# A change to a kernel

A Trainium2 kernel in raw Bass. Each change is traced through the code before it is run; then its result is given, and at the end why.

## The inputs

From the reference program:

~~~python
kernel_name = 'mk_decoder_postln_d1_seqx_r4_f02ba1'
~~~

The reference program's inputs, by name, type and shape:

~~~text
x: float32 [16, 256, 256]
ctx_1024: float32 [16, 256, 256]
itok_BxSx2_0_63: int32 [16, 256, 2]
L0_attn_qkv_weight: float32 [768, 256]
L0_attn_proj_weight: float32 [256, 256]
L0_attn_proj_bias: float32 [256]
L0_xattn_Wq: float32 [256, 256]
L0_xattn_Wk: float32 [256, 256]
L0_xattn_Wv: float32 [256, 256]
L0_xattn_Wo: float32 [256, 256]
L0_xattn_bo: float32 [256]
L0_ffn_U1: float32 [256, 64]
L0_ffn_V1: float32 [64, 1024]
L0_ffn_b1: float32 [1024]
L0_ffn_U2: float32 [1024, 64]
L0_ffn_V2: float32 [64, 256]
L0_ffn_b2: float32 [256]
~~~

## The kernel

This version passes the check below. Parts that the changes do not touch are left out, as marked.

~~~python
from contextlib import ExitStack
import numpy as np
import concourse.bass as bass
from concourse import mybir
F32 = mybir.dt.float32
F32R = mybir.dt.float32r
F16 = mybir.dt.float16
I32 = mybir.dt.int32
U32 = mybir.dt.uint32
ALU = mybir.AluOpType
ACT = mybir.ActivationFunctionType
AX = mybir.AxisListType
P = 128
B, T, C = 16, 256, 256
TT = T // P
CC = C // P
# ... lines 17 to 22 left out
NB = 3
# ... lines 24 to 44 left out
def wait(eng, sem, value):
    if not isinstance(value, int) or value > 0:
        eng.wait_ge(sem, value)
def build(nc, a):
    ctx = ExitStack()
    with ctx:
# ... lines 51 to 79 left out
        cos_t, sin_t = (tables[:, i * B * T // 2:(i + 1) * B * T // 2].bitcast(F16) for i in range(2))
# ... lines 81 to 103 left out
        y1 = sb("y1", [P, TT, C])
# ... lines 105 to 107 left out
        mr1 = sb("mr1", [P, TT])
        nm1 = sb("nm1", [P, TT])
        nm2 = sb("nm2", [P, TT])
        rs1 = sb("rs1", [P, TT])
        x1_tm = sb("x1_tm", [P, TT, C])
        x1b = sb("x1b", [P, NB, TT, C])
        x1_fm = parts("x1_fm", [P, CC, T])
        k16 = sb("k16", [P, CC, T], F16)
        q16 = sb("q16", [P, CC, T], F16)
        rot, k_rot = sb("rot", [P, CC, T], F16), sb("k_rot", [P, CC, T], F16)
        q_cos, k_cos = sb("q_cos", [P, CC, T], F16), sb("k_cos", [P, CC, T], F16)
        q_sin, k_sin = sb("q_sin", [P, CC, T], F16), sb("k_sin", [P, CC, T], F16)
# ... lines 120 to 151 left out
        FR = [pb(f"FR{i}", [P, 512]) for i in range(2)]
        BK = [pb(f"BK{i}", [P, 512]) for i in range(2)]
# ... lines 154 to 164 left out
        s_k_placed = [[sem(f"s_k_placed{i}_{e}") for e in range(2)] for i in range(NB)]
        s_k_const = sem("s_k_const")
        s_q_placed = [sem(f"s_q_placed{i}") for i in range(NB)]
# ... lines 168 to 174 left out
        s_x_hi, s_xs, s_c_hi, s_cs = map(sem, ("s_x_hi", "s_xs", "s_c_hi", "s_cs"))
# ... lines 176 to 181 left out
        s_q1_mm, s_kv1_mm, s_k2_mm, s_v2_mm, s_vk_mm, s_lin_mm = map(
            sem, ("s_q1_mm", "s_kv1_mm", "s_k2_mm", "s_v2_mm", "s_vk_mm", "s_lin_mm"))
# ... lines 184 to 187 left out
        s_q1_ev, s_kv1_ev, s_k2_ev, s_v2_ev, s_vk_ev, s_lin_ev = map(
            sem, ("s_q1_ev", "s_kv1_ev", "s_k2_ev", "s_v2_ev", "s_vk_ev", "s_lin_ev"))
        s_lint_ev, s_proj_ev, s_x1t_ev, s_q2_ev = map(sem, ("s_lint_ev", "s_proj_ev", "s_x1t_ev", "s_q2_ev"))
# ... lines 191 to 195 left out
        s_q_part, s_k_part = sem("s_q_part"), sem("s_k_part")
# ... lines 197 to 205 left out
        s_mr1 = sem("s_mr1")
        s_xb, s_x1, s_x1b, s_x2, s_x2b, s_y = map(sem, ("s_xb", "s_x1", "s_x1b", "s_x2", "s_x2b", "s_y"))
        s_apart = sem("s_apart")
        def wait_apart(eng, sem, value):
            wait(eng, sem, value)
            eng.sem_inc(s_apart, 1)
        N_W_REST = 5
        N_K_DMA, N_Q_DMA = 4, 2
        def on(i):
            return 0 <= i < B
        LAST = B - 1
# ... lines 217 to 227 left out
        N_DVE_LO = 6
        SA, SB = SC
# ... lines 230 to 235 stand in the diff
                wait(sp, s_xs, m - 1)
                sp.dma_start(x_fm[:, m % 2], a["x_fm"][m]).then_inc(s_x_fm[m % 2], 16)
            def load_x_tm(m):
                wait(sp, s_proj_ev, m - 1)
                sp.dma_start(x_tm[:, m % 2], a["x_tm"][m]).then_inc(s_x_tm[m % 2], 16)
            def load_c(m):
                wait(sp, s_cs, m - 1)
                sp.dma_start(c_fm[:, m % 2], a["c_fm"][m]).then_inc(s_c_fm[m % 2], 16)
            def place_k(n):
                sp.wait_ge(s_k_rope, n + 1)
                wait(sp, s_s2_mm, NQ * (n - 2))
                for e in range(2):
                    for s in range(2):
                        for f in range(2):
                            src, dst = PR * (e + 2 * s) + D2 * f, TR * s + D2 * f
                            sp.dma_start(
                                k_blk[n % NB][dst:dst + D2].rearrange("p (c e) f t -> p c e f t", e=2)[:, :, e, f],
                                k_rope[src:src + D2]).then_inc(s_k_placed[n % NB][e], 16)
            def place_q(n):
                sp.wait_ge(s_q_rope, n + 1)
                grp = q_grp[n % NB][:].rearrange("p (c e) t -> p e c t", e=2)
                for s in range(2):
                    src, dst = TR * s + PR, TR * s
                    sp.dma_start(grp[dst:dst + PR, 1], grp[src:src + PR, 0]).then_inc(s_q_placed[n % NB], 16)
            def stage_in(k, dst, name):
                sp.dma_start(dst, a[name]).then_inc(s_stage[k], 16)
            for c in range(2):
                sp.dma_start(pos[64 * c:64 * c + 64], a["pos"][c].unsqueeze(0).broadcast_to([4, B, T])
# ... lines 264 to 276 left out
            sp.wait_ge(s_k_zeros, NB)
# ... lines 278 to 292 left out
            def tables_in(lo, hi, done):
                for i, dst in enumerate((cos_t, sin_t)):
                    sp.dma_start(dst[:, lo:hi], a["rope"][i].rearrange("c h f n -> (c h f) n")[:, lo:hi].unsqueeze(0)
                                 .broadcast_to([8, D2, hi - lo])).then_inc(done, 16)
# ... lines 297 to 302 left out
            sp.dma_start(b_o2[:], a["b_o2"].unsqueeze(0).broadcast_to([P, C])).then_inc(s_b_o2, 16)
# ... lines 304 to 311 left out
            place_q(0)
# ... lines 313 to 318 left out
            sp.dma_start(b_ff2[:], a["b_ff2"].unsqueeze(0).broadcast_to([P, C])).then_inc(s_b_ff2, 16)
            tables_of_pair(0)
            load_x_tm(3)
            place_q(1)
            for b in range(B):
                if on(b + 4):
                    load_x_fm(b + 4)
                if on(b + 3):
# ... lines 327 to 336 stand in the diff
                    load_x_tm(b + 4)
            def fetch(i, h):
# ... lines 339 to 349 left out
            sp.wait_ge(s_proj_ev, B)
# ... lines 351 to 355 left out
            for h in range(2):
                sp.wait_ge(s_x2_out[h], 16 * (B // 2))
# ... lines 358 to 363 left out
        def _(pool):
            def split_in(m, src, dst, loaded, used, s_hi, s_lo):
                pool.wait_ge(loaded[m % 2], 16 * (m // 2 + 1))
                for done, count in used:
                    wait(pool, done, count)
                hi, lo, x = flat(dst[0][:]), flat(dst[1][:]), flat(src[:, m % 2])
                pool.tensor_scalar(hi, x, 1.0, 0.0, ALU.mult, ALU.add).then_inc(s_hi, 1)
                pool.wait_ge(s_hi, m + 1)
                pool.tensor_tensor(lo, x, hi.bitcast(F32), ALU.subtract).then_inc(s_lo, 1)
            def split_x(m):
                split_in(m, x_fm, xs_fm, s_x_fm, ((s_kv1_mm, 2 * m), (s_q1_mm, m)), s_x_hi, s_xs)
            def split_c(m):
                split_in(m, c_fm, cs_fm, s_c_fm, ((s_v2_mm, m), (s_k2_mm, m)), s_c_hi, s_cs)
            def residual_bias(m):
                pool.wait_ge(s_x_tm[m % 2], 16 * (m // 2 + 1))
                if m == 0:
# ... lines 380 to 406 stand in the diff
                                   ALU.add).then_inc(s_q_rope, 1)
            def att_scale(p):
                pool.wait_ge(s_rden2, p + 1)
                out = flat(lin_tm[:]).rearrange("p (q b u d) -> p q b u d", q=2, b=T // HP, u=2)
                for half in range(2):
                    part = slice(2 * half, 2 * half + 2)
                    pool.tensor_tensor(out[:, :, :, half], o_tok[:, part, :, 0:D2],
                                       rden2[:, part].unsqueeze(3).broadcast_to([P, 2, T // HP, D2]), ALU.mult
                                       ).then_inc(s_att_ev, 1)
            def att_lo(p):
                pool.wait_ge(s_att_hi, p + 1)
                pool.wait_ge(s_att_raw, p + 1)
                pool.tensor_tensor(flat(att_fm[1][:]), flat(att_raw[:]), flat(att_fm[0][:]).bitcast(F32), ALU.subtract
                                   ).then_inc(s_attt_ev, 1)
            def rstd1(n):
                if n == 0:
                    pool.wait_ge(s_half, 1)
                pool.wait_ge(s_ve1, 2 * n + 2)
                pool.tensor_tensor(rs1[:], ve1[:], minus_half[:], ALU.pow).then_inc(s_rs1, 1)
                pool.wait_ge(s_rs1, n + 1)
                pool.tensor_tensor(mr1[:], nm1[:], rs1[:], ALU.mult).then_inc(s_mr1, 1)
            def residual2(n):
                pool.wait_ge(s_x1, 2 * n + 2)
                if n == 0:
                    pool.wait_ge(s_b_o2, 16)
                wait(pool, s_wo_ev, n - 2)
                pool.tensor_tensor(x1b[:, n % NB], x1_tm[:], b_o2[:].unsqueeze(1).broadcast_to([P, TT, C]),
                                   ALU.add).then_inc(s_x1b, 1)
            def norm2(q):
# ... lines 436 to 438 left out
                wait(pool, s_x2t_mm, q)
                for t in range(TT):
                    pool.tensor_scalar(x2_tm[:, t], y2[:, t], nm2[:, t:t + 1], rs2[:, t:t + 1],
                                       ALU.add, ALU.mult).then_inc(s_x2, 1)
            def keep_x2(q):
# ... lines 444 to 446 left out
                wait(pool, s_x2_out[q % 2], 16 * (q // 2))
                pool.tensor_tensor(x2b[:, q % 2], x2_tm[:],
# ... lines 449 to 474 stand in the diff
            pool.memset(kv1_tm[:], 1.0).then_inc(s_ones, 1)
            for i in range(NB):
                pool.memset(k_blk[i][:].bitcast(F32), 0.0).then_inc(s_k_zeros, 1)
            for i in range(NB):
                pool.memset(v_aug[i][:], 1.0).then_inc(s_v_ones, 1)
            split_x(0)
# ... lines 481 to 486 left out
            split_x(1)
            residual_bias(0)
            split_c(1)
            weights_lo(Q2, s_qo_lo)
            rstd1(0)
            split_x(2)
# ... lines 493 to 498 stand in the diff
            weights_lo(O2, s_qo_lo)
            split_x(3)
            residual2(1)
            weights_lo(V1, s_ff_lo)
            weights_lo(DD2, s_ff_lo)
            residual_bias(2)
# ... lines 505 to 507 left out
            att_scale(LAST - 1)
            att_lo(LAST - 1)
            keep_x2(LAST - 2)
            att_scale(LAST)
            norm2(LAST - 1)
            att_lo(LAST)
# ... lines 514 to 516 left out
            def norm3(i):
                for h in range(2):
# ... lines 519 to 523 left out
                    for t in range(TT):
                        pool.tensor_scalar(y_out[:, h, t], y3[:, h, t], nm3[:, h, t:t + 1], rs3[:, h, t:t + 1],
                                           ALU.add, ALU.mult).then_inc(s_y, 1)
# ... lines 527 to 530 left out
        def _(act):
# ... lines 532 to 536 left out
            act.dma_start(b_p1[:], a["b_p1"].unsqueeze(0).broadcast_to([P, C])).then_inc(s_b_p1, 16)
# ... lines 538 to 546 left out
            act.activation(tab[:, 2], red[:, 0], ACT.Sin, scale=-1.0).then_inc(s_tab, 1)
            act.wait_ge(s_ones, 1)
            def ev_q1(m):
                act.wait_ge(s_q1_mm, m + 1)
                act.activation(q1_fm[:].rearrange("p c t -> p (c t)"), BK[0][:], ACT.Relu).then_inc(s_q1_ev, 1)
            def ev_kv1(m, t, src):
                act.wait_ge(s_kv1_mm, 2 * m + t + 1)
                act.activation(kv1_tm[:, t, :, 0:P], src[:].rearrange("p (c e) -> p c e", e=P),
                               ACT.Relu).then_inc(s_kv1_ev, 1)
            def ev_v2(n, src=BK[0]):
                if n == 0:
                    act.wait_ge(s_v_ones, NB)
                act.wait_ge(s_v2_mm, n + 1)
                act.activation(v_aug[n % NB][:, :, :, 0:D2],
                               src[:].rearrange("p (t h d) -> p t h d", t=TT, h=H2),
                               ACT.Copy).then_inc(s_v2_ev, 1)
            def ev_k2(n, src=FR[0]):
                act.wait_ge(s_k2_mm, n + 1)
                wait(act, s_k_rope, n)
                act.activation(flat(k16[:]), src[:], ACT.Copy).then_inc(s_k2_ev, 1)
            def ev_q2(n, src=FR[0]):
                act.wait_ge(s_q2_mm, n + 1)
                wait(act, s_q_rope, n)
                act.activation(flat(q16[:]), src[:], ACT.Copy).then_inc(s_q2_ev, 1)
            def ev_shift(b):
                act.wait_ge(s_shift_mm, b + 1)
                act.activation(q_grp[b % NB][TR + PR:P], shift_t16[TR + PR:P].unsqueeze(1).broadcast_to([PR, HC, T]),
                               ACT.Copy).then_inc(s_shift_ev, 1)
# ... lines 575 to 586 stand in the diff
                act.activation(flat(att_fm[0][:]), flat(att_raw[:]), ACT.Copy).then_inc(s_att_hi, 1)
            def ev_x1(n, src=FR[0]):
                act.wait_ge(s_x1t_mm, n + 1)
                act.activation(flat(x1_fm[0][:]), src[:], ACT.Copy).then_inc(s_x1_hi, 1)
            def ev_x2t(q):
                act.wait_ge(s_x2t_mm, q + 1)
                act.activation(x2_fm[:].rearrange("p c t -> p (c t)"), FR[1][:], ACT.Copy).then_inc(s_x2t_ev, 1)
            def ev_p(q):
                act.wait_ge(s_p_mm, q + 1)
                wait(act, s_p_ev, q)
                act.activation(p_hi[R:P], FR[1][R:P, 0:T], ACT.Copy).then_inc(s_p_hi, 1)
                act.activation(p_fm[0:R, q * T:(q + 1) * T], FR[1][0:R, 0:T], ACT.Copy).then_inc(s_p_hi, 1)
            def exp_chunk(b, j):
                if b == 0 and j == 0:
                    act.wait_ge(s_tab_out, 16 * 8)
                    act.wait_ge(s_w_lo, N_DVE_LO)
                    act.wait_ge(s_qo_lo, 2)
                    act.wait_ge(s_ff_lo, 2)
                act.wait_ge(s_s2_mm, NQ * b + j + 1)
                wait(act, s_pv_mm, NQ * b + j - 3)
                act.activation(probs[:, j % 4], (SC[j % 2] if b == LAST else SB)[:], ACT.Exp, scale=SCALE).then_inc(s_exp, 1)
            def step(b):
# ... lines 609 to 653 stand in the diff
            weights_hi(P1)
            ev_k2(0, SA0)
            ev_v2(0, SA1)
            weights_hi(Q2)
            ev_kv1(1, 0, SB0)
# ... lines 659 to 665 stand in the diff
            ev_q2(0, SB1)
            weights_hi(O2)
            ev_lint(1)
            act.preload_act_table(ACT.Exp)
            ev_kv1(2, 0, BK[1])
# ... lines 671 to 677 stand in the diff
            ev_lint(2, FR[1])
            def last_step():
                exp_chunk(LAST - 1, 7)
                ev_shift(LAST)
                exp_chunk(LAST, 0)
                exp_chunk(LAST, 1)
                ev_x2t(LAST - 2)
                exp_chunk(LAST, 2)
                exp_chunk(LAST, 3)
                ev_p(LAST - 2)
                exp_chunk(LAST, 4)
                ev_att(LAST - 1)
                exp_chunk(LAST, 5)
                exp_chunk(LAST, 6)
                exp_chunk(LAST, 7)
# ... lines 693 to 697 left out
            def gelu(i, f):
# ... lines 699 to 701 left out
                act.activation(gel[:, f], SC[f % 4 // 2][:].rearrange("p h t -> p (h t)")[
                    :, FB * (f % 2):FB * (f % 2) + FB], ACT.Gelu_apprx_tanh,
                    bias=b_ff1[:, f:f + 1]).then_inc(s_gelu, 1)
# ... lines 705 to 707 left out
            act.wait_ge(s_pv_mm, NQ * B - 2)
            for f in range(4):
                gelu(0, f)
            act.wait_ge(s_pv_mm, NQ * B)
# ... lines 712 to 732 left out
        def _(dve):
# ... lines 734 to 739 left out
            dve.tensor_scalar(ang[:], ang[:], freq[:, 0:1], None, ALU.mult).then_inc(s_ang, 1)
            dve.wait_ge(s_ang, 2)
            for k, quarter in enumerate((0.0, 0.25)):
                ins = dve.tensor_scalar(turns[:, k], ang[:], 1.0 / TWO_PI, quarter, ALU.mult, ALU.add)
# ... lines 744 to 747 left out
            dve.scalar_tensor_tensor(red[:], turns[:], -PI_A, ang[:].unsqueeze(1).broadcast_to([P, 2, T]),
                                     ALU.mult, ALU.add).then_inc(s_ang, 1)
            dve.wait_ge(s_ang, 5)
            dve.scalar_tensor_tensor(red[:], turns[:], -PI_B, red[:], ALU.mult, ALU.add).then_inc(s_ang, 1)
# ... lines 752 to 757 left out
            dve.scalar_tensor_tensor(red[:], turns[:], -PI_C, red[:], ALU.mult, ALU.add).then_inc(s_ang, 1)
# ... lines 759 to 768 left out
            def vk(n, src=FR[1]):
                dve.wait_ge(s_vk_mm, n + 1)
                dve.tensor_tensor(vk_sb[:], src[:, 0:CC * VW].rearrange("p (c e) -> p c e", c=CC),
# ... lines 772 to 779 stand in the diff
                dve.wait_ge(s_lin_den, 3 * n + 3)
                for t in range(TT):
                    for c in range(CC):
                        ins = dve.tensor_tensor(
                            lin_tm[:, t, c * P:(c + 1) * P].rearrange("p (h e) -> p h e", h=G1),
                            den[t][:, c, 0:P].rearrange("p (h e) -> p h e", h=G1),
                            rden1[:, t, c].unsqueeze(2).broadcast_to([P, G1, D1]), ALU.mult)
                    ins.then_inc(s_lin_ev, 1)
# ... lines 788 to 790 left out
            def k_halves(n):
                dve.wait_ge(s_k2_ev, n + 1)
                turn_halves(k_rot, k16, s_k_rot)
            def rope_k_first():
                cos, sin = (t[:, 0:T].unsqueeze(1).broadcast_to([P, CC, T]) for t in (cos_t, sin_t))
                dve.wait_ge(s_tab_first, 32)
                dve.tensor_tensor(k_cos[:], k16[:], cos, ALU.mult).then_inc(s_k_part, 1)
                dve.wait_ge(s_k_rot, 1)
                dve.tensor_tensor(k_sin[:], k_rot[:], sin, ALU.mult).then_inc(s_k_part, 1)
                dve.wait_ge(s_k_part, 2)
                dve.tensor_tensor(k_rope[:], k_cos[:], k_sin[:], ALU.add).then_inc(s_k_rope, 1)
            def q_halves(n):
                dve.wait_ge(s_q2_ev, n + 1)
                turn_halves(rot, q16, s_q_rot)
            def rope_q(n):
                q_halves(n)
                if n == 0:
                    dve.wait_ge(s_q_zeros, NB)
                cos, sin = (t[:, n * T:(n + 1) * T].unsqueeze(1).broadcast_to([P, CC, T]) for t in (cos_t, sin_t))
                dve.tensor_tensor(q_cos[:], q16[:], cos, ALU.mult).then_inc(s_q_part, 1)
                dve.wait_ge(s_q_rot, n + 1)
                dve.tensor_tensor(q_sin[:], rot[:], sin, ALU.mult).then_inc(s_q_part, 1)
            def rope_q_sum(n):
                wait(dve, s_s2_mm, NQ * (n - 2))
                dve.wait_ge(s_q_part, 2 * n + 2)
# ... lines 816 to 821 left out
            def add1(n, src=FR[1]):
                dve.wait_ge(s_proj_mm, n + 1)
                dve.wait_ge(s_xb, n + 1)
                wait(dve, s_x1, 2 * n)
                dve.tensor_tensor(y1[:], src[:].rearrange("p (t c) -> p t c", t=TT), x_tm[:, n % 2], ALU.add
                                  ).then_inc(s_proj_ev, 1)
# ... lines 828 to 835 left out
            def stats1(n):
                stats(y1, (s_proj_ev, n + 1), st1, s_st1, mv1, s_mv1, 2 * n)
                dve.tensor_scalar(ve1[:], mv1[:, :, 1], LN_EPS, None, ALU.add).then_inc(s_ve1, 1)
                dve.tensor_scalar(nm1[:], mv1[:, :, 0], -1.0, None, ALU.mult).then_inc(s_ve1, 1)
# ... lines 840 to 843 left out
            def ev_p(p):
                dve.wait_ge(s_p_hi, 2 * p + 2)
                dve.tensor_tensor(p_fm[R:P, p * T:(p + 1) * T], FR[1][R:P, 0:T], p_hi[R:P].bitcast(F32),
                                  ALU.subtract).then_inc(s_p_ev, 1)
            def row_max(b, c, src=SA):
                t, q = c % TT, S1_GROUPS[c // TT]
                dve.wait_ge(s_s1_mm, NQ * b + c + 1)
                dve.tensor_reduce(nmax[:, t, :, 2 * q:2 * q + 2], src[:].rearrange("p (s f) t -> p s f t", s=2),
                                  AX.X, ALU.max, negate=True).then_inc(s_max, 1)
            def shift(b):
                dve.wait_ge(s_max, NQ * b + NQ)
                dve.tensor_scalar(nmax_c[:], nmax[:], MAX_CLAMP, -MAX_CLAMP, ALU.min, ALU.max).then_inc(s_shift_part, 1)
                dve.wait_ge(s_shift_part, 2 * b + 1)
                src = nmax_c[:].rearrange("p t u h -> p (t u) h")
                out = shift16[:].rearrange("p t (u z h) -> p (t u) z h", u=2, z=NQ)
                dve.tensor_scalar(out[:, :, 6], src, 1.0 / MAX_UNIT, None, ALU.mult).then_inc(s_shift_part, 1)
                dve.wait_ge(s_shift_part, 2 * b + 2)
                dve.scalar_tensor_tensor(out[:, :, 7], out[:, :, 6], -MAX_UNIT, src,
                                         ALU.mult, ALU.add).then_inc(s_shift, 1)
            def ev_shift(b):
                dve.wait_ge(s_shift_mm, b + 1)
                dve.tensor_copy(q_grp[b % NB][PR:2 * PR], shift_t16[PR:2 * PR].unsqueeze(1).broadcast_to([PR, HC, T])
                                ).then_inc(s_shift_ev, 1)
            def turn_pv(b, half):
                dve.wait_ge(s_pv_mm, NQ * b + NQ // 2 * (half + 1))
                dve.transpose(o_tok[:, 2 * half:2 * half + 2].rearrange("p q b r -> p (q b r)"), BK[half][:]
                              ).then_inc((s_pvc_ev, s_pvd_ev)[half], 1)
# ... lines 871 to 874 left out
            def att_turn(p):
                dve.wait_ge(s_att_ev, 2 * p + 2)
                wait(dve, s_attt_ev, p)
                dve.transpose(flat(att_raw[:]), flat(lin_tm[:])).then_inc(s_att_raw, 1)
            def raise_p(i):
                if i == 0:
                    dve.wait_ge(s_q_rope, B)
                    dve.wait_ge(s_k_rope, B)
                dve.wait_ge(s_p_ev, 2 * i + 2)
                dve.tensor_copy(p_up[R:P, i * FB:(i + 1) * FB], p_fm[0:R, i * FB:(i + 1) * FB]).then_inc(s_p_up, 1)
            def add2(p, src=BK[1]):
                dve.wait_ge(s_wo_mm, p + 1)
                dve.wait_ge(s_x1b, p + 1)
                wait(dve, s_x2, 2 * p)
                dve.tensor_tensor(y2[:], src[:].rearrange("p (t c) -> p t c", t=TT), x1b[:, p % NB], ALU.add
                                  ).then_inc(s_wo_ev, 1)
            def stats2(p):
                stats(y2, (s_wo_ev, p + 1), st2, s_st2, mv2, s_mv2, 2 * p)
                dve.tensor_scalar(ve2[:], mv2[:, :, 1], LN_EPS, None, ALU.add).then_inc(s_ve2, 1)
# ... lines 894 to 948 stand in the diff
            k_halves(0)
            lint(0, SA0)
            add1(0, SA1)
            stats1(0)
            rope_k_first()
            vk(1, BK[1])
            k_halves(1)
            ev_x1(0, SB0)
            lin(1)
            rope_q(0)
            rope_q_sum(0)
            lint(1)
            row_max(0, 0)
            add1(1, FR[0])
            row_max(0, 1, SB)
            stats1(1)
            row_max(0, 2)
            vk(2, BK[1])
            row_max(0, 3, SB)
            lin(2, (BK[1], BK[0]))
            ev_x1(1, FR[1])
            row_max(0, 4)
            rope_q(1)
            rope_q_sum(1)
            row_max(0, 5, SB)
            lint(2, FR[1])
            row_max(0, 6)
            row_max(0, 7, SB)
            shift(0)
            for b in range(LAST):
                step(b)
            ev_shift(LAST)
# ... lines 981 to 998 left out
            ev_p(LAST - 1)
            add2(LAST)
            stats2(LAST)
            def ffn_block(i):
# ... lines 1003 to 1012 left out
                for h in range(2):
                    stats(y3[:, h], (s_y3, 2 * i + h + 1), st3[:, h], s_st3, mv3[:, h], s_mv3, 4 * i + 2 * h)
                    dve.tensor_scalar(ve3[:, h], mv3[:, h, :, 1], LN_EPS, None, ALU.add).then_inc(s_ve3, 1)
                    dve.tensor_scalar(nm3[:, h], mv3[:, h, :, 0], -1.0, None, ALU.mult).then_inc(s_ve3, 1)
            ffn_block(0)
            ev_p(LAST)
# ... lines 1019 to 1022 left out
        def _(pe):
# ... lines 1024 to 1028 left out
            def feature_major(out, w, col, x):
                for o in range(CC):
                    mm = product(out[:, o * T:(o + 1) * T],
# ... lines 1032 to 1037 stand in the diff
            def kv1(m, t, out):
                if t == 0:
                    pe.wait_ge(s_xs, m + 1)
                    if m >= 3:
                        pe.wait_ge(s_proj_ev, m)
                product(out[:], lambda i, c: xs_fm[i][:, c, t * P:(t + 1) * P],
                        lambda i, c: w_kv1[i][:, c]).then_inc(s_kv1_mm, 1)
            def kv1_first():
                pe.wait_ge(s_xs, 1)
# ... lines 1047 to 1053 left out
            def project(dst, src, w, t):
                return product(dst[:, t * C:(t + 1) * C], lambda i, c: src[i][:, c, t * P:(t + 1) * P],
                               lambda i, c: w[i][:, c])
# ... lines 1057 to 1063 stand in the diff
                    pe.wait_ge(s_pvc_ev, n - 1)
                for t in range(TT):
                    mm = project(out, cs_fm, w_v2, t)
                mm.then_inc(s_v2_mm, 1)
            def vk(m, out=FR[1]):
                pe.wait_ge(s_kv1_ev, 2 * m + 2)
                for c in range(CC):
                    for t in range(TT):
                        mm = pe.matmul(out[:, c * VW:(c + 1) * VW], kv1_tm[:, t, c, 0:P], kv1_tm[:, t, CC + c],
# ... lines 1073 to 1085 stand in the diff
                mm.then_inc(s_lin_mm, 1)
            def turn(dst, src, done):
# ... lines 1088 to 1095 left out
            def proj1(m, out=FR[1]):
                pe.wait_ge(s_lint_ev, m + 1)
                for t in range(TT):
                    mm = project(out, lin_fm, w_p1, t)
# ... lines 1100 to 1107 stand in the diff
                feature_major(out, w_q2, 0, x1_fm).then_inc(s_q2_mm, 1)
            def scores1(n, c):
                t, q = c % TT, S1_GROUPS[c // TT]
                out = SC[c % 2] if n == 0 else SA
                if n == 0 and c == 0:
                    pe.wait_ge(s_k_const, 16 * 2 * NB)
                if c == 0:
                    pe.wait_ge(s_k_placed[n % NB][0], 16 * N_K_DMA * (n // NB + 1))
                    pe.wait_ge(s_q_rope, n + 1)
                if c == HC:
                    pe.wait_ge(s_k_placed[n % NB][1], 16 * N_K_DMA * (n // NB + 1))
                    pe.wait_ge(s_q_placed[n % NB], 16 * N_Q_DMA * (n // NB + 1))
                wait(pe, s_max, NQ * n + c if n > 0 else c - 1)
                for s in range(2):
                    rows = slice(TR * s, TR * s + SR)
                    mm = pe.matmul(out[:, 2 * s:2 * s + 2].rearrange("p h t -> p (h t)"),
                                   q_grp[n % NB][rows, q, t * P:(t + 1) * P],
                                   k_blk[n % NB][rows, q].rearrange("p f t -> p (f t)"), start=True, stop=True)
                mm.then_inc(s_s1_mm, 1)
            def shift_t(b):
                if b == 0:
                    pe.wait_ge(s_w_rest, 16 * N_W_REST)
                    pe.wait_ge(s_q2_ev, 2)
                pe.wait_ge(s_shift, b + 1)
                if on(b + 2):
                    pe.wait_ge(s_lint_ev, b + 3)
                else:
                    pe.wait_ge(s_q2_ev, B)
                for t in range(TT):
                    mm = pe.transpose(shift_t16[:, t * P:(t + 1) * P], shift16[:, t], ident16[:])
                mm.then_inc(s_shift_mm, 1)
            def scores2(b, j):
                q, t = j // 2, j % 2
                out = SC[j % 2] if b == LAST else SB
                if j == 0:
                    pe.wait_ge(s_shift_ev, 2 * b + 2)
                if b < LAST:
                    wait(pe, s_exp, NQ * b + j)
                elif j > 0:
                    pe.wait_ge(s_exp, NQ * b + j - 1)
                for f in range(2):
                    for s in range(2):
                        rows = slice(TR * s, TR * (s + 1))
                        mm = pe.matmul(out[:, 2 * s + f], k_blk[b % NB][rows, q, f, t * P:(t + 1) * P],
                                       q_grp[b % NB][rows, q], start=True, stop=True)
                mm.then_inc(s_s2_mm, 1)
            def pv(b, j):
                q, t = j // 2, j % 2
                pe.wait_ge(s_exp, NQ * b + j + 1)
                if j == 0:
                    pe.wait_ge(s_v2_ev, min(b + 2, B))
                    if on(b + 3):
                        pe.wait_ge(s_q1_ev, b + 4)
                    if b == LAST:
                        pe.wait_ge(s_pvc_ev, b)
                if j == 4 and b < LAST:
                    wait(pe, s_wo_ev, b)
                elif j == 4:
                    pe.wait_ge(s_pvd_ev, b)
                for k in range(HC):
                    mm = pe.matmul(BK[q // 2][HP * k:HP * (k + 1), (q % 2) * T:(q % 2 + 1) * T],
                                   v_aug[b % NB][:, t, HC * q + k], probs[:, j % 4, k],
                                   start=(t == 0), stop=(t == TT - 1))
                mm.then_inc(s_pv_mm, 1)
            def wo(p, out=BK[1]):
# ... lines 1173 to 1175 left out
                for t in range(TT):
                    mm = project(out, att_fm, w_o2, t)
# ... lines 1178 to 1187 stand in the diff
            def p_ff(q):
                pe.wait_ge(s_x2t_ev, q + 1)
                for c in range(CC):
                    mm = pe.matmul(FR[1][:, 0:T], w_u1[:, c], x2_fm[:, c], start=(c == 0), stop=(c == CC - 1))
# ... lines 1192 to 1266 stand in the diff
            for _ in range(6):
                pe.matmul(BK[1][:], kv1_tm[:, 0, 0, 0:P], kv1_tm[:].rearrange("p t c e -> p (t c e)")[:, 0:512],
# ... lines 1269 to 1273 left out
            k2(0, SA0)
            vk(0, out=BK[1])
            pe.wait_ge(s_w_lo, V2 + 1)
            v2(0, SA1)
            lin(0, 0, FR[0])
            lin(0, 1, FR[1])
            kv1(1, 0, SB0)
            pe.wait_ge(s_early_const, 32)
            pe.wait_ge(s_k2_ev, 1)
            lin_t(0, SA0)
            kv1(1, 1, SB1)
# ... lines 1285 to 1288 left out
            vk(1, out=BK[1])
            k2(1, SA0)
            lin(1, 0, FR[0])
            lin(1, 1, FR[1])
            x1_t(0, SB0)
            v2(1)
            pe.wait_ge(s_qo_lo, 1)
            q2(0, SB1)
            lin_t(1)
            kv1(2, 0, BK[1])
            kv1(2, 1, FR[1])
            pe.wait_ge(s_k2_ev, 2)
            pe.wait_ge(s_proj_ev, 1)
            scores1(0, 0)
            proj1(1, FR[0])
            pe.wait_ge(s_q2_ev, 1)
# ... lines 1305 to 1368 left out
            def v2_ff(i):
                pe.wait_ge(s_qf_ev, i + 1)
                for h in range(2):
                    if not isinstance(i, int) or i > 0:
                        pe.wait_ge(s_y3, 2 * i + h - 1)
                    else:
                        pe.wait_ge((s_pvc_ev, s_wo_ev)[h], B)
# ... lines 1376 to 1389 left out
            pe.wait_ge(s_exp, NQ * B - 1)
# ... lines 1391 to 1464 left out
~~~

## The check

Each version is built for the chip and then run in the instruction-level simulator with its race detector on. The run must end, and the outputs must be finite and agree with the reference within bounds. A version can fail by a data race, a semaphore race, a deadlock, NaN or inf, wrong values, a read of memory that it has not written, or a refusal by the build. The simulator fills memory that was never written with NaN and refuses most reads of bytes that still belong to an earlier tile. The race detector takes semaphore waits and drains, with what follows from them, as order. Queue order serves between TensorE's matmuls and transposes, except in the row-tile case below; on another engine it does not order a compute instruction's write after an earlier compute instruction's read, whatever the distance. It also counts as data races, when nothing orders them, two engines on one PSUM bank and 32-partition quadrant, reads included; two matmuls from different row tiles of one tiling mode into one bank and quadrant; and two Pool instructions in which different Q7 cores both read or both write the same 16 partitions, the cores being counted from each operand's start partition. A wait on an engine's compute instruction covers its earlier compute instructions. Most reads of SBUF or PSUM bytes last written under another tensor's name are refused, padding included.

## Change 1, to the kernel above

~~~diff
--- before.py
+++ after.py
@@ -230,6 +230,8 @@
         SA0, SA1, SB0, SB1 = (s[:, 2 * i:2 * i + 2].rearrange("p h t -> p (h t)") for s in SC for i in range(2))
         shift_t16 = FR[0][:].bitcast(F16)[:, 0:T]
         block = ctx.enter_context(nc.Block())
+        def table(t, n):
+            return t[:, n * T:(n + 1) * T].unsqueeze(1).broadcast_to([P, CC, T])
         @block.sync
         def _(sp):
             def load_x_fm(m):
@@ -327,10 +329,10 @@
                     load_c(b + 3)
                 if on(b + 2):
                     place_k(b + 2)
+                if on(b + 2):
+                    place_q(b + 2)
                 if on(b - 2):
                     keep(b - 2)
-                if on(b + 2):
-                    place_q(b + 2)
                 if b % 2 == 0 and on(b + 4):
                     tables_of_pair(b // 2 + 1)
                 if on(b + 4):
@@ -380,27 +382,26 @@
                     pool.wait_ge(s_b_p1, 16)
                 pool.tensor_tensor(x_tm[:, m % 2], x_tm[:, m % 2], b_p1[:].unsqueeze(1).broadcast_to([P, TT, C]),
                                    ALU.add).then_inc(s_xb, 1)
-            def rope_k(n):
-                cos, sin = (t[:, n * T:(n + 1) * T].unsqueeze(1).broadcast_to([P, CC, T]) for t in (cos_t, sin_t))
+            def rope_k_cos(n):
                 if n == 1:
                     pool.wait_ge(s_tab_first, 32)
                 if n >= 2 and n % 2 == 0:
                     pool.wait_ge(s_tab_in[(n // 2 - 1) % 2], 32 * ((n // 2 - 1) // 2 + 1))
                 pool.wait_ge(s_k2_ev, n + 1)
-                pool.tensor_tensor(k_cos[:], k16[:], cos, ALU.mult).then_inc(s_k_part, 1)
+                pool.tensor_tensor(k_cos[:], k16[:], table(cos_t, n), ALU.mult).then_inc(s_k_part, 1)
+            def rope_k(n):
                 pool.wait_ge(s_k_rot, n + 1)
-                pool.tensor_tensor(k_sin[:], k_rot[:], sin, ALU.mult).then_inc(s_k_part, 1)
-                if n >= 1:
-                    for e in range(2):
-                        pool.wait_ge(s_k_placed[(n - 1) % NB][e], 16 * N_K_DMA * ((n - 1) // NB + 1))
+                pool.tensor_tensor(k_sin[:], k_rot[:], table(sin_t, n), ALU.mult).then_inc(s_k_part, 1)
+                for e in range(2):
+                    pool.wait_ge(s_k_placed[(n - 1) % NB][e], 16 * N_K_DMA * ((n - 1) // NB + 1))
                 pool.wait_ge(s_k_part, 2 * n + 2)
                 pool.tensor_tensor(k_rope[:], k_cos[:], k_sin[:], ALU.add).then_inc(s_k_rope, 1)
+            def rope_q_cos(n):
+                pool.wait_ge(s_q2_ev, n + 1)
+                pool.tensor_tensor(q_cos[:], q16[:], table(cos_t, n), ALU.mult).then_inc(s_q_part, 1)
             def rope_q(n):
-                cos, sin = (t[:, n * T:(n + 1) * T].unsqueeze(1).broadcast_to([P, CC, T]) for t in (cos_t, sin_t))
-                pool.wait_ge(s_q2_ev, n + 1)
-                pool.tensor_tensor(q_cos[:], q16[:], cos, ALU.mult).then_inc(s_q_part, 1)
                 pool.wait_ge(s_q_rot, n + 1)
-                pool.tensor_tensor(q_sin[:], rot[:], sin, ALU.mult).then_inc(s_q_part, 1)
+                pool.tensor_tensor(q_sin[:], rot[:], table(sin_t, n), ALU.mult).then_inc(s_q_part, 1)
                 wait(pool, s_s2_mm, NQ * (n - 2))
                 pool.wait_ge(s_q_part, 2 * n + 2)
                 pool.tensor_tensor(q_grp[n % NB][:].rearrange("p (c e) t -> p e c t", e=2)[:, 0], q_cos[:], q_sin[:],
@@ -449,26 +450,29 @@
                                    b_ff2[:].unsqueeze(1).broadcast_to([P, TT, C]), ALU.add).then_inc(s_x2b, 1)
             def step(b):
                 n, m, p, q = b + 2, b + 3, b - 1, b - 2
+                if on(n):
+                    rstd1(n)
                 if on(q):
                     norm2(q)
                 if on(n):
-                    rstd1(n)
+                    rope_k_cos(n)
+                if on(p):
+                    att_scale(p)
+                if on(n):
+                    rope_k(n)
+                    residual2(n)
+                if on(p):
+                    att_lo(p)
+                if on(n):
+                    rope_q_cos(n)
+                if on(m):
+                    residual_bias(m)
                 if on(m + 1):
                     split_x(m + 1)
-                if on(p):
-                    att_scale(p)
-                if on(n):
-                    rope_k(n)
-                if on(p):
-                    att_lo(p)
-                if on(m):
-                    residual_bias(m)
+                if on(n):
+                    rope_q(n)
                 if on(q):
                     keep_x2(q)
-                if on(n):
-                    rope_q(n)
-                if on(n):
-                    residual2(n)
                 if on(m):
                     split_c(m)
             pool.memset(minus_half[:], -0.5).then_inc(s_half, 1)
@@ -493,6 +497,7 @@
             residual2(0)
             residual_bias(1)
             pool.wait_ge(s_q_rope, 1)
+            rope_k_cos(1)
             rope_k(1)
             split_c(2)
             rstd1(1)
@@ -575,12 +580,12 @@
             def ev_lint(m, src=FR[0]):
                 act.wait_ge(s_lint_mm, m + 1)
                 act.activation(flat(lin_fm[0][:]), src[:], ACT.Copy).then_inc(s_lin_hi, 1)
-            def norm1(n):
-                act.wait_ge(s_mr1, n + 1)
-                wait(act, s_x1b, n)
-                for t in range(TT):
-                    act.activation(x1_tm[:, t], y1[:, t], ACT.Identity, bias=mr1[:, t:t + 1],
-                                   scale=rs1[:, t:t + 1]).then_inc(s_x1, 1)
+            def norm1(n, t):
+                if t == 0:
+                    act.wait_ge(s_mr1, n + 1)
+                    wait(act, s_x1b, n)
+                act.activation(x1_tm[:, t], y1[:, t], ACT.Identity, bias=mr1[:, t:t + 1],
+                               scale=rs1[:, t:t + 1]).then_inc(s_x1, 1)
             def ev_att(p):
                 act.wait_ge(s_att_raw, p + 1)
                 wait(act, s_wo_mm, p)
@@ -609,45 +614,40 @@
                 n, m, p, q = b + 2, b + 3, b - 1, b - 2
                 if on(p):
                     exp_chunk(p, 7)
-                if on(b):
-                    ev_shift(b)
+                ev_shift(b)
+                exp_chunk(b, 0)
                 if on(m):
                     ev_kv1(m, 0, FR[1])
-                    ev_q1(m)
-                if on(b):
-                    exp_chunk(b, 0)
+                if on(n):
+                    norm1(n, 0)
                 if on(m):
                     ev_kv1(m, 1, FR[0])
-                if on(b):
-                    exp_chunk(b, 1)
-                if on(n):
-                    norm1(n)
-                if on(n):
-                    ev_k2(n)
-                if on(b):
-                    exp_chunk(b, 2)
+                exp_chunk(b, 1)
+                if on(n):
+                    ev_k2(n, FR[1])
+                if on(m):
+                    ev_q1(m)
+                exp_chunk(b, 2)
+                if on(n):
+                    norm1(n, 1)
+                if on(q):
+                    ev_x2t(q)
+                exp_chunk(b, 3)
                 if on(n):
                     ev_x1(n)
-                if on(b):
-                    exp_chunk(b, 3)
+                if on(q):
+                    ev_p(q)
                 if on(p):
                     ev_att(p)
-                if on(q):
-                    ev_x2t(q)
+                exp_chunk(b, 4)
                 if on(n):
                     ev_q2(n)
-                if on(q):
-                    ev_p(q)
-                if on(b):
-                    exp_chunk(b, 4)
-                if on(b):
-                    exp_chunk(b, 5)
-                if on(n):
-                    ev_v2(n)
+                exp_chunk(b, 5)
                 if on(m):
                     ev_lint(m)
-                if on(b):
-                    exp_chunk(b, 6)
+                if on(n):
+                    ev_v2(n)
+                exp_chunk(b, 6)
             ev_kv1(0, 0, FR[1])
             ev_kv1(0, 1, FR[0])
             ev_q1(0)
@@ -659,7 +659,8 @@
             ev_lint(0, SA0)
             ev_kv1(1, 1, SB1)
             ev_q1(1)
-            norm1(0)
+            norm1(0, 0)
+            norm1(0, 1)
             ev_k2(1, SA0)
             ev_x1(0, SB0)
             ev_v2(1)
@@ -671,7 +672,8 @@
             ev_kv1(2, 1, FR[1])
             weights_hi(V1)
             ev_q1(2)
-            norm1(1)
+            norm1(1, 0)
+            norm1(1, 1)
             weights_hi(DD2)
             ev_x1(1, FR[1])
             ev_q2(1)
@@ -772,8 +774,8 @@
                                   vk_mask[:].unsqueeze(1).broadcast_to([P, CC, VW]), ALU.mult).then_inc(s_vk_ev, 1)
             def lin(n, src=FR):
                 den = [src[t][:, 0:CC * VW].rearrange("p (c e) -> p c e", c=CC) for t in range(TT)]
+                dve.wait_ge(s_lin_mm, 2 * n + TT)
                 for t in range(TT):
-                    dve.wait_ge(s_lin_mm, 2 * n + t + 1)
                     dve.tensor_scalar(den1[:, t], den[t][:, :, P:VW], DEN_EPS, None, ALU.add).then_inc(s_lin_den, 1)
                 dve.wait_ge(s_lin_den, 3 * n + 2)
                 dve.reciprocal(rden1[:], den1[:]).then_inc(s_lin_den, 1)
@@ -894,55 +896,44 @@
                 dve.tensor_scalar(nm2[:], mv2[:, :, 0], -1.0, None, ALU.mult).then_inc(s_ve2, 1)
             def step(b):
                 n1, n, m, p, q = b + 1, b + 2, b + 3, b - 1, b - 2
+                row_max(n1, 0)
+                ev_shift(b)
                 if on(n):
                     add1(n)
-                if on(b):
-                    ev_shift(b)
-                if on(n1):
-                    row_max(n1, 0)
+                    stats1(n)
+                row_max(n1, 1)
                 if on(q):
                     stats2(q)
-                if on(n1):
-                    row_max(n1, 1)
-                if on(n):
-                    stats1(n)
+                row_max(n1, 2)
                 if on(p):
                     turn_pv(p, 1)
-                if on(n1):
-                    row_max(n1, 2)
+                row_max(n1, 3)
                 if on(p):
                     att_norm(p)
-                if on(n1):
-                    row_max(n1, 3)
                 if on(n):
                     k_halves(n)
+                if on(m):
+                    vk(m, FR[0])
                 if on(p):
                     att_turn(p)
+                row_max(n1, 4)
                 if on(n):
                     ev_x1(n)
-                if on(m):
-                    vk(m)
-                if on(n1):
-                    row_max(n1, 4)
-                if on(n):
-                    q_halves(n)
                 if on(q):
                     ev_p(q)
+                row_max(n1, 5)
+                turn_pv(b, 0)
+                row_max(n1, 6)
+                if on(m):
+                    lin(m)
                 if on(p):
                     add2(p)
-                if on(n1):
-                    row_max(n1, 5)
-                if on(b):
-                    turn_pv(b, 0)
-                if on(m):
-                    lin(m)
-                if on(n1):
-                    row_max(n1, 6)
+                if on(n):
+                    q_halves(n)
                 if on(m):
                     lint(m)
-                if on(n1):
-                    row_max(n1, 7)
-                    shift(n1)
+                row_max(n1, 7)
+                shift(n1)
             vk(0, BK[1])
             weights_lo(P1)
             lin(0)
@@ -1032,6 +1023,7 @@
                                  lambda i, c: w[i][:, c, col + o * P:col + (o + 1) * P], lambda i, c: x[i][:, c])
                 return mm
             def q1(m):
+                pe.wait_ge(s_xs, m + 1)
                 if m >= 3:
                     pe.wait_ge(s_v2_ev, m - 1)
                 feature_major(BK[0], w_q1, 0, xs_fm).then_inc(s_q1_mm, 1)
@@ -1057,7 +1049,9 @@
             def k2(n, out=FR[0]):
                 pe.wait_ge(s_cs, n + 1)
                 if on(n + 1) and n >= 2:
-                    pe.wait_ge(s_kv1_ev, 2 * (n + 1) + 2)
+                    pe.wait_ge(s_kv1_ev, 2 * (n + 1) + 1)
+                elif n >= 2:
+                    pe.wait_ge(s_proj_ev, B)
                 feature_major(out, w_k2, 0, cs_fm).then_inc(s_k2_mm, 1)
             def v2(n, out=BK[0]):
                 if n >= 2:
@@ -1073,13 +1067,14 @@
                                        start=(t == 0), stop=(t == TT - 1))
                 mm.then_inc(s_vk_mm, 1)
             def lin(m, t, out):
-                if t == 0:
-                    pe.wait_ge(s_q1_ev, m + 1)
-                    pe.wait_ge(s_vk_ev, m + 1)
-                    if m >= 3:
-                        pe.wait_ge(s_q2_ev, m)
+                pe.wait_ge(s_q1_ev, m + 1)
+                pe.wait_ge(s_vk_ev, m + 1)
+                if t == 0 and m >= 3:
+                    pe.wait_ge(s_q2_ev, m)
                 elif m >= 5:
                     pe.wait_ge(s_p_ev, m - 4)
+                elif m >= 3:
+                    pe.wait_ge(s_k2_ev, m)
                 for c in range(CC):
                     mm = pe.matmul(out[:, c * VW:(c + 1) * VW], q1_fm[:, c, t * P:(t + 1) * P], vk_sb[:, c],
                                    start=True, stop=True)
@@ -1100,8 +1095,8 @@
                 mm.then_inc(s_proj_mm, 1)
             def x1_t(n, out=FR[0]):
                 pe.wait_ge(s_x1, 2 * n + 2)
-                if n >= 2:
-                    pe.wait_ge(s_k2_ev, n + 1)
+                if on(n + 1) and n >= 2:
+                    pe.wait_ge(s_vk_ev, n + 2)
                 turn(out, x1_tm, s_x1t_mm)
             def q2(n, out=FR[0]):
                 pe.wait_ge(s_x1t_ev, n + 1)
@@ -1178,10 +1173,8 @@
                 mm.then_inc(s_wo_mm, 1)
             def x2_t(q):
                 pe.wait_ge(s_x2, 2 * q + 2)
-                if on(q + 5):
-                    pe.wait_ge(s_vk_ev, q + 6)
-                elif q + 5 == B:
-                    pe.wait_ge(s_proj_ev, B)
+                if on(q + 4):
+                    pe.wait_ge(s_k2_ev, q + 5)
                 else:
                     pe.wait_ge(s_p_ev, q)
                 turn(FR[1], x2_tm, s_x2t_mm)
@@ -1192,75 +1185,59 @@
                 mm.then_inc(s_p_mm, 1)
             def step(b):
                 n1, n, m, p, q = b + 1, b + 2, b + 3, b - 1, b - 2
-                if on(n1):
-                    scores1(n1, 0)
+                scores1(n1, 0)
                 if on(p):
                     scores2(p, 7)
-                if on(b):
-                    shift_t(b)
+                shift_t(b)
                 if on(m):
-                    kv1(m, 0, FR[1])
                     q1(m)
-                if on(n1):
-                    scores1(n1, 1)
-                if on(b):
-                    scores2(b, 0)
                 if on(p):
                     pv(p, 6)
                     pv(p, 7)
+                scores2(b, 0)
+                scores1(n1, 1)
                 if on(m):
+                    kv1(m, 0, FR[1])
                     kv1(m, 1, FR[0])
-                if on(n1):
-                    scores1(n1, 2)
-                if on(b):
-                    scores2(b, 1)
-                if on(n):
-                    k2(n)
-                if on(n1):
-                    scores1(n1, 3)
-                if on(b):
-                    scores2(b, 2)
-                    pv(b, 0)
-                    pv(b, 1)
-                if on(n):
-                    x1_t(n)
+                scores1(n1, 2)
+                scores2(b, 1)
+                if on(n):
+                    k2(n, FR[1])
+                scores1(n1, 3)
+                scores2(b, 2)
                 if on(m):
-                    vk(m)
-                if on(n1):
-                    scores1(n1, 4)
-                if on(b):
-                    scores2(b, 3)
+                    vk(m, FR[0])
                 if on(q):
                     x2_t(q)
-                if on(n):
-                    q2(n)
+                pv(b, 0)
+                pv(b, 1)
+                scores2(b, 3)
+                scores1(n1, 4)
+                if on(n):
+                    x1_t(n)
                 if on(q):
                     p_ff(q)
+                pv(b, 2)
+                pv(b, 3)
+                scores1(n1, 5)
+                scores2(b, 4)
+                if on(n):
+                    q2(n)
+                scores2(b, 5)
+                scores1(n1, 6)
+                if on(m):
+                    lin(m, 1, FR[1])
+                    lin(m, 0, FR[0])
                 if on(p):
                     wo(p)
-                if on(n1):
-                    scores1(n1, 5)
-                if on(b):
-                    scores2(b, 4)
-                    pv(b, 2)
-                    pv(b, 3)
-                if on(m):
-                    lin(m, 0, FR[0])
-                    lin(m, 1, FR[1])
-                if on(n1):
-                    scores1(n1, 6)
-                if on(b):
-                    scores2(b, 5)
                 if on(n):
                     v2(n)
                 if on(m):
                     lin_t(m)
-                if on(n1):
-                    scores1(n1, 7)
-                if on(b):
-                    scores2(b, 6)
-                    pv(b, 4)
-                    pv(b, 5)
+                scores2(b, 6)
+                scores1(n1, 7)
+                pv(b, 4)
+                pv(b, 5)
                 if on(m):
                     proj1(m)
             pe.wait_ge(s_ones, 1)
~~~

### Trace

1. The diff, in its order.
   - `table(t, n)`: shared view of `cos_t`/`sin_t`.
   - SP: `place_q(b+2)` moves ahead of `keep(b-2)`.
   - Pool ropes: split into `rope_k_cos`/`rope_k` and `rope_q_cos`/`rope_q`. They touch `k_cos`, `q_cos`, `s_k_part`, `s_q_part`; the `n >= 1` guard goes.
   - Pool `step`: reordered; `residual2(n)` now stands before `att_lo(p)`.
   - ACT: `norm1` split by `t`, `step` reordered, `ev_k2` reads FR[1].
   - DVE: `lin` waits once for both `s_lin_mm`; `step` reordered; `vk` reads FR[0].
   - PE: waits of `q1`, `k2`, `lin`, `x1_t`, `x2_t` altered; `step` reordered; `k2` to FR[1], `vk` to FR[0], `lin` t=1 before t=0.

2. Small hunks. `table` gives the same slices as the removed tuples. Does dropping `n >= 1` make `rope_k(0)` index -1? The first batch is done by `rope_k_first` on DVE, and the printed Pool prologue starts at `rope_k(1)`, which waits `s_k_placed[0][e]` for 64. The suspicion closes there.

3. FR[0] on PE in a middle trip, b=5, n=7, m=8.
   - `shift_t(5)` waits `s_lint_ev` 8, the reads of `lin_t(7)`.
   - `kv1(8,1,FR[0])` follows `scores2(5,0)`, which waits `s_shift_ev` 12, both readers of the transposed shift.
   - `vk(8,FR[0])` waits `s_kv1_ev` 18.
   - `x1_t(7)` waits `s_vk_ev` 9, which is `vk(8)` on DVE.
   - `q2(7)` waits `s_x1t_ev` 8.
   - `lin(8,0)` waits `s_q2_ev` 8, which is `ev_q2(7)`.
   Each reader of that bank is covered. At b=13, m is off, and `x1_t(15)` rests on the earlier `s_shift_ev` wait, since only `shift_t` used the bank.

4. FR[1] in the same trip.
   - `kv1(8,0)` waits `s_proj_ev` 8, which is `add1(7)`.
   - `k2(7,FR[1])` waits `s_kv1_ev` 17, the first half of kv1(8).
   - `x2_t(3)` waits `s_k2_ev` 8.
   - `lin(8,1)` waits `s_p_ev` 4, which is `ev_p(3)`.
   First trips: b=0 and b=1 have no `x2_t`, and `lin(3,1)` waits `s_k2_ev` 3, `lin(4,1)` waits 4, both the evacuation of that step's `k2`. At b=14, `x2_t(12)` waits `s_p_ev` 12, the evacuation of `p_ff(11)`; `ev_p` on DVE itself waits `s_p_hi`, so the ACT readers are in. `k2(15)` waits `s_proj_ev` 16. No PSUM conflict is found in FR[1].

5. BK[0] and BK[1]. `q1(8)` waits `s_v2_ev` 7, which is `v2(6)`. `pv(5,0)` waits `s_q1_ev` 9, and `v2(7)` waits `s_pvc_ev` 6, which is `turn_pv(5,0)`. `pv(5,4)` waits `s_wo_ev` 5, which is `add2(4)`. These hold.

6. Is `lin_tm` rewritten by DVE `lin(m)` while `att_turn(p)` still reads it? Both are on DVE and queue order does not serve. Between them `lin` waits `s_lin_den` 3n+3, incremented by DVE instructions after `att_turn(p)`; a wait on an engine's compute instruction covers its earlier compute instructions. Closed.

7. Pool `step`, first trips, looking for waits that cannot be met. The new order is `rstd1(n)`, `norm2(q)`, `rope_k_cos(n)`, `att_scale(p)`, `rope_k(n)`, `residual2(n)`, `att_lo(p)`, and so on. `residual2` holds `wait(pool, s_wo_ev, n - 2)`. At b=0, n=2 the value is 0, so `wait` issues nothing, and p=-1 has no `att_lo`. This trip passes that place.

8. At b=1, n=3, p=0: `residual2(3)` waits `s_wo_ev` >= 1. `s_wo_ev` is incremented by `add2(p)` alone among the printed lines, once per batch. The first such increment is `add2(0)`, in DVE's `step(1)`; the DVE prologue prints no `add2`. Is the count right? `x1b[:, n % NB]` with NB=3 writes slot 0, whose previous content is batch 0, read by `add2(0)`. The wait is therefore the true guard for `add2(0)`, not an older one.

9. What does `add2(0)` need? `dve.wait_ge(s_wo_mm, p + 1)`, so `wo(0)` on PE must finish. `wo(0)` multiplies `project(out, att_fm, w_o2, t)`, which takes both halves of `att_fm`. The low half `att_fm[1]` is written by Pool's `att_lo(0)`, which signals `s_attt_ev`. The opening lines of `wo` (1173-1175) are left out. Without a wait reaching `att_lo(p)` the old version would race on `att_fm[1]`, so a passing kernel must hold one.

10. Where does `att_lo(0)` stand? In Pool's `step(1)`, directly after `residual2(3)`. The Trainium skill's PSUM page states that the GpSimd queue is strict FIFO, so the stopped wait keeps `att_lo(0)` from being issued. The circle: `residual2(3)` -> `add2(0)` -> `wo(0)` -> `att_lo(0)` -> behind `residual2(3)`.

11. Could another increment open the circle? In the old Pool order `att_lo(p)` preceded `residual2(n)`, so the same wait was met in the same step. In the new order `att_lo(0)` is called nowhere earlier: `step(0)` has p=-1, and the printed tail calls it only for LAST-1 and LAST. PE's `pv(1,4)` also waits `s_wo_ev` 1, so PE stops too.

12. Does anything fail before b=1 reaches this? `residual2(3)` needs `s_x1` 8, from `norm1(3,0)` and `norm1(3,1)`. The latter stands after `exp_chunk(1,2)`, which waits `s_pv_mm` 7, met by `pv(0,6)`. `rope_k(3)` waits `s_k_rot` 4 from `k_halves(3)`, ahead of `att_turn(0)` on DVE, and the placements of batch 2, which SP issues in its own b=0. `att_scale(0)` needs only `att_norm(0)`. So Pool arrives at `residual2(3)` and stays. No race was found on the way in steps 3 to 6.

13. Weighing: the PSUM reassignment is matched by its new waits, but moving `residual2(n)` ahead of `att_lo(p)` closes a four-link wait circle from b=1 on every schedule. The only unseen link is the opening wait of `wo`, which its read of `att_fm[1]` requires. The forecast is a hang in the second main step.

Verdict before the run: it deadlocks (chance of passing: 3 in 100).

### Result

The version deadlocked.

~~~text
DeadlockException: Deadlock detected!
simulate(): machine quiescent with 43 timeline(s) still parked — deadlock:
  core 0 I-1531: parked on SemWait { wait: SyncWait { sync_type: semaphore, id: 172, ant_name: Some("s_lint_mm"), wait_mode: sem_ge_imm, wait_value: Some(5), wait_reg: None }, receive_overhead_ns: 8 }
  core 0 I-168: parked on SemWait { wait: SyncWait { sync_type: semaphore, id: 214, ant_name: Some("s_q_rope"), wait_mode: sem_ge_imm, wait_value: Some(4), wait_reg: None }, receive_overhead_ns: 0 }
  core 0 I-2703: parked on SemWait { wait: SyncWait { sync_type: semaphore, id: 180, ant_name: Some("s_wo_mm"), wait_mode: sem_ge_imm, wait_value: Some(1), wait_reg: None }, receive_overhead_ns: 11 }
  core 0 I-4684: parked on SemWait { wait: SyncWait { sync_type: semaphore, id: 202, ant_name: Some("s_attt_ev"), wait_mode: sem_ge_imm, wait_value: Some(1), wait_reg: None }, receive_overhead_ns: 29 }
[cut]
~~~

## Trying a fix

Step 10 found it. s_wo_mm 1 is DVE's add2(0); s_attt_ev 1 is likely PE's opening wait of wo(0); s_lint_mm 5 and s_q_rope 4 are ev_lint(4) and place_q(3), stalled behind. Pool's line is cut. residual2 must follow att_lo; after rope_q, add2 is already past.

~~~diff
--- before.py
+++ after.py
@@ -461,5 +461,4 @@
                 if on(n):
                     rope_k(n)
-                    residual2(n)
                 if on(p):
                     att_lo(p)
@@ -472,4 +471,5 @@
                 if on(n):
                     rope_q(n)
+                    residual2(n)
                 if on(q):
                     keep_x2(q)
~~~

att_lo(p) now runs without s_wo_ev, so wo(p), add2(p) and q_halves(n) can follow, then rope_q(n) and residual2(n). Its count n - 2 still guards the x1b slot, and norm1(n + 1, 0) needs s_x1b only in the next step. No count changes. The risk is a race in the reordered later steps or the left-out tails that the deadlock hid; a walk through the printed waits finds none. Chance of passing: 86 in 100.

The patched version passed the check.

The pass bears out that `residual2(n)` ahead of `att_lo(p)` closed the circle, though the patch also moves it behind `rope_q(n)`, so the run does not isolate the one crossing. In the reordered later trips and the left-out tails the check found no second fault. It does not prove the guessed opening wait of `wo`, and it settles nothing about the chip. That `add2(p)` is past after `rope_q(n)` rests on `q_halves(n)` following it on DVE and on the left-out `turn_halves`. No wait was added or changed. The patch cures the fault.

## Why change 1 failed

The deciding rule is that one engine's stream does not pass a blocked wait. The Trainium skill's PSUM page calls the GpSimd queue strict FIFO; the circle itself comes from the code and the message. Before the change, `att_lo(p)` and `rope_q(n)` both stood ahead of `residual2(n)`, so its wait for `s_wo_ev` held back nothing that `add2(p)` needed. A chip would hang too, since the semaphore increments needed are never issued (not run).

The trace in hindsight. Steps 8 to 10 decided it, and they hold. Step 11 is false in "PE's `pv(1,4)` also waits `s_wo_ev` 1, so PE stops too": in `step(1)` PE meets `wo(0)` before `pv(1,4)`. The message shows a wait on `s_attt_ev` 1, likely that of `wo(0)`, so `pv(1,4)` is not reached. Step 9 rested on the left-out opening lines of `wo`; the parked wait supports it. The PSUM findings of steps 3 to 5 reach into middle and last trips that the stopped run did not exercise; the pass of the patched version supports them.

To carry over. When calls are reordered within one engine's stream, follow each wait of the call moved earlier through the other engines' producers, and see whether the chain needs a call that now stands behind it; start at the first trip where the waited value exceeds 0.
